# A change to a kernel

A Trainium2 kernel in raw Bass. Each change is traced through the code before it is run; then its result is given, and at the end why.

## The inputs

From the reference program:

~~~python
kernel_name = 'mk_flamingo_gated_d2_seqx_r8_e08ac3'
~~~

The reference program's inputs, by name, type and shape:

~~~text
x: float32 [16, 64, 256]
ctx_2048: float32 [16, 64, 256]
mask_Bx1xSxS_fk0: float32 [16, 1, 64, 64]
g_xattn: float32 [2]
g_ffn: float32 [2]
L0_xattn_Wq: float32 [256, 256]
L0_xattn_Wk: float32 [256, 256]
L0_xattn_Wv: float32 [256, 256]
L0_xattn_Wo: float32 [256, 256]
L0_xattn_gate: float32 [1, 32, 1, 1]
L0_ffn_wg: float32 [256, 8]
L0_ffn_W: float32 [8, 256, 256]
L0_ffn_b: float32 [8, 256]
L1_xattn_w: float32 [256]
L1_xattn_u: float32 [256]
L1_ffn_w_gate: float32 [8, 256]
L1_ffn_w1: float32 [8, 704, 256]
L1_ffn_w2: float32 [8, 256, 704]
L1_ffn_w3: float32 [8, 704, 256]
~~~

## The kernel

This version passes the check below. Parts that the changes do not touch are left out, as marked.

~~~python
import math
from contextlib import ExitStack
import concourse.bass as bass
from concourse import mybir
F32 = mybir.dt.float32
F32R = mybir.dt.float32r
I32 = mybir.dt.int32
BF16 = mybir.dt.bfloat16
ALU = mybir.AluOpType
ACT = mybir.ActivationFunctionType
AX = mybir.AxisListType
B, S, HID, H = 16, 64, 256, 32
D = HID // H
P = 128
BT = 2
NT = B // BT
T1 = NT - 2
KT = HID // P
# ... lines 19 to 30 left out
C_HM = 160
# ... lines 32 to 48 left out
I = 704
# ... lines 50 to 56 left out
def build(nc, A, out, H4):
# ... lines 58 to 64 left out
    with ctx:
# ... lines 66 to 71 left out
        def sb(name, shape, dt=F32):
            return front.enter_context(nc.sbuf_tensor(name, shape, dt))
        def mid(name, shape, dt=F32):
            return middle.enter_context(nc.sbuf_tensor(name, shape, dt))
        def at(name, shape, dt=F32):
# ... lines 77 to 79 left out
        def sem(name):
            return ctx.enter_context(nc.semaphore(name))
# ... lines 82 to 84 left out
        CN = keep("CN", [P, C_N])
# ... lines 86 to 98 left out
        MK = mid("MK", [P, B, S])
# ... lines 100 to 102 left out
        HC = mid("HC", [P, KT, BT, P])
        qw = mid("qw", [P, HID])
        kw = mid("kw", [P, BT, HID])
        qt = mid("qt", [P, HID])
        qt2 = mid("qt2", [P, HID])
        qr = mid("qr", [P, G, 2, HG * D])
        kt1 = mid("kt1", [P, BT, HID])
        kt2 = mid("kt2", [P, BT, HID])
        kr = mid("kr", [P, BT, G, 2, HG * D])
        qs = mid("qs", [P, G, BT, S], F32R)
        Vx0 = mid("Vx0", [P, H, BT, 2, D + 1])
        Qx0 = mid("Qx0", [P, G, BT, HG, S], F32R)
        Kh0 = mid("Kh0", [P, BT, G, P], F32R)
        Kl0 = mid("Kl0", [P, BT, G, P], F32R)
        mk20 = mid("mk20", [P, BT, P], F32R)
        mhalf = sb("mhalf", [P, 1])
        st = sb("st", [P, 4, 6])
        mv = sb("mv", [P, 4, 2])
        rstd = sb("rstd", [P, 4, 2])
        wg1 = sb("wg1", [P, KT, NE])
# ... lines 123 to 128 stand in the diff
        thg = sb("thg", [P, H])
        lg = sb("lg", [P, 6, 8])
        comb = sb("comb", [P, E0])
        CT = sb("CT", [P, KT, B * S])
        h3 = sb("h3", [P, HID])
        kk = sb("kk", [P, KT * BT, S])
        Op = sb("Op", [P, KT * BT, S + 1])
        dd = sb("dd", [P, KT, BT * S])
        AR = sb("AR", [P, 2, 2, KT, BT * S])
        EX = sb("EX", [P, 2, KT, BT * S])
        VE = sb("VE", [P, 2, 2, KT * BT, S])
        PQ = sb("PQ", [P, 2, KT * BT, S + 1])
        ND = sb("ND", [P, 2, KT * BT, S])
        yy = sb("yy", [P, KT, BT * S])
        b0 = sb("b0", [E0, HID])
        wg0 = sb("wg0", [P, KT, E0])
        h2 = sb("h2", [P, HID])
        h2T = sb("h2T", [P, KT, P])
        combT = sb("combT", [E0, P])
        h2h = sb("h2h", [P, KT, P], F32R)
        h2l = sb("h2l", [P, KT, P], F32R)
        w0h = sb("w0h", [P, KT, E0, HID], F32R)
        w0l = sb("w0l", [P, KT, E0, HID], F32R)
# ... lines 152 to 158 left out
        mk2 = [mk20, at("mk21", [P, BT, P], F32R)]
# ... lines 160 to 168 left out
        w0_raw = ((0, 0, E0, Pt[:, :, :, :, :].rearrange("p g h b s -> p (g h b s)").rearrange("p (e n) -> p e n", n=HID)),
                  (1, 0, E0 // 2, AR[:, :, :, :, :].rearrange("p a i c s -> p (a i c s)").rearrange("p (e n) -> p e n", n=HID)),
                  (1, E0 // 2, E0 // 2, VE[:, :, :, :, :].rearrange("p i j c s -> p (i j c s)").rearrange("p (e n) -> p e n", n=HID)))
# ... lines 172 to 238 left out
        ld_const, ld_x0, ld_x, ld_gate, ld_proj, ld_attn, ld_ffn = (sem(n) for n in ("ld_const", "ld_x0", "ld_x", "ld_gate", "ld_proj", "ld_attn", "ld_ffn"))
        zeroed, mrow_zero, half_in, prep, prep_act = sem("zeroed"), sem("mrow_zero"), sem("half_in"), sem("prep"), sem("prep_act")
        ln_sync = [sem(f"ln{i}_sync") for i in range(4)]
        gate_step = sem("gate_step")
        held = sem("held")
        ln_eps = [sem(f"ln{i}_eps") for i in range(4)]
        ln_stat = [sem(f"ln{i}_stat") for i in range(4)]
        ln_rstd = [sem(f"ln{i}_rstd") for i in range(4)]
        ln_done = [sem(f"ln{i}_done") for i in range(4)]
        hnT, hc_self, hc_ctx = sem("hnT"), sem("hc_self"), sem("hc_ctx")
        q_in, k_in = sem("q_in"), sem("k_in")
        q_mm, kv_mm, q_rot, k_rot, v_in = sem("q_mm"), sem("kv_mm"), sem("q_rot"), sem("k_rot"), sem("v_in")
        qT, kT, q_hi, k_hi, q_lo, k_lo = sem("qT"), sem("kT"), sem("q_hi"), sem("k_hi"), sem("q_lo"), sem("k_lo")
        qx, mk_in = sem("qx"), sem("mk_in")
        s_mm, s_max, mT, m_hi, m_lo, m_row = sem("s_mm"), sem("s_max"), sem("mT"), sem("m_hi"), sem("m_lo"), sem("m_row")
        t_mm, p_exp, pv_mm, o_in, ao_in = sem("t_mm"), sem("p_exp"), sem("pv_mm"), sem("o_in"), sem("ao_in")
        aoT_mm, aoT_in, wo_mm, x1_in = sem("aoT_mm"), sem("aoT_in"), sem("wo_mm"), sem("x1_in")
        h2T_mm, h2T_in, lg_mm, l_max, l_exp, comb_in = (sem(n) for n in ("h2T_mm", "h2T_in", "lg_mm", "l_max", "l_exp", "comb_in"))
        combT_mm, combT_in, e_mm, e_add = sem("combT_mm"), sem("combT_in"), sem("e_mm"), sem("e_add")
        h3T_mm, kk_in, arg_in, dec_exp, ev_in = sem("h3T_mm"), sem("kk_in"), sem("arg_in"), sem("dec_exp"), sem("ev_in")
        y_in, yT_mm, x3_in = sem("y_in"), sem("yT_mm"), sem("x3_in")
        h4T_mm, h4T_in, rl_mm, rl_in, x_out = sem("h4T_mm"), sem("h4T_in"), sem("rl_mm"), sem("rl_in"), sem("x_out")
        rope_step, heads_step, mix_step, wkv_step, mk_hi = (sem(n) for n in ("rope_step", "heads_step", "mix_step", "wkv_step", "mk_hi"))
        ld_w, ld_e13, ld_e2 = sem("ld_w"), [sem(f"ld_e13{i}") for i in range(2)], [sem(f"ld_e2{i}") for i in range(2)]
        h4_out, h4_late, x_late, z_out, zr = sem("h4_out"), sem("h4_late"), sem("x_late"), sem("z_out"), sem("zr")
# ... lines 264 to 269 stand in the diff
        routeb, valw_in, tw_mm, wts_in = sem("routeb"), sem("valw_in"), sem("tw_mm"), sem("wts_in")
        idx_cp, xT_mm, xT_in, up_mm, silu, h_in = (sem(n) for n in ("idx_cp", "xT_mm", "xT_in", "up_mm", "silu", "h_in"))
        gathered = [sem(f"gathered{i}") for i in range(2)]
        hT_mm, hT_in_a, hT_in_v, y_mm, y_sc, added, idx_cp2 = (sem(n) for n in ("hT_mm", "hT_in_a", "hT_in_v", "y_mm", "y_sc", "added", "idx_cp2"))
        block = ctx.enter_context(nc.Block())
        def after(eng, s, t, per, n):
            if isinstance(t, int):
                if t * per + n > 0:
                    eng.wait_ge(s, t * per + n)
            else:
                eng.wait_ge(s, t * per + n)
        def over_tiles(eng, body):
            body(0, 0, False, False, True)
            body(1, 1, False, True, True)
            with eng.Fori(1, NT // 2 - 1) as pair:
                body(pair * 2, 0, True, True, True)
                body(pair * 2 + 1, 1, True, True, True)
            body(NT - 2, 0, True, True, True)
            body(NT - 1, 1, True, True, False)
        def wkv_products(eng, u):
            after(eng, dec_exp, u, 3, 3)
            v = CT[:, :, bass.ts(u, P)]
            for i in range(2):
                eng.tensor_tensor(VE[:, i, 0, :, :].rearrange("p (c b) s -> p c (b s)", c=KT),
# ... lines 294 to 300 stand in the diff
            after(eng, ev_in, u, 2, 2)
            for j in range(2):
                after(eng, nd_mul, u, 2, j + 1)
                eng.tensor_tensor(ND[:, j, :, :], ND[:, j, :, :], VE[:, 1, j, :, :], ALU.add).then_inc(nd_sum, 1)
        def two_on(t, nxt):
            return nxt and not (isinstance(t, int) and t == NT - 2)
        class Chain:
            def __init__(self, eng, s, t, per, n=0):
                self.eng, self.s, self.t, self.per, self.n = eng, s, t, per, n
            def __call__(self, ins):
                self.n += 1
                ins.then_inc(self.s, 1)
                self.eng.wait_ge(self.s, self.t * self.per + self.n)
            def end(self):
                assert self.n == self.per, self.n
        @block.sync
        def _(sp):
            sp.dma_start(X[:, 0, :], x_rows[:, 0, :]).then_inc(ld_x0, 16)
            sp.dma_start(CN[:, :], A["const"]).then_inc(ld_const, 16)
            for name, dst in (("Wq", wq), ("Wkv", wkv)):
                sp.dma_start(dst[:, :, :], A[name].rearrange("(c p) n -> p c n", p=P)).then_inc(ld_proj, 16)
            sp.dma_start(CT[:, :, :], ctxT).then_inc(ld_proj, 16)
            for half in range(2):
                sp.dma_start(MK[half * S:(half + 1) * S, :, :], mask_rows).then_inc(ld_attn, 16)
            sp.dma_start(wo[:, :, :], A["Wo"].rearrange("(c p) n -> p c n", p=P)).then_inc(ld_attn, 16)
            sp.dma_start(X[:, 1:NT, :], x_rows[:, 1:NT, :]).then_inc(ld_x, 16)
            sp.dma_start(wc[:, :], A["wdec"]).then_inc(ld_ffn, 16)
            sp.dma_start(uc[:, :], A["u"]).then_inc(ld_ffn, 16)
# ... lines 329 to 355 left out
            def early13(j):
# ... lines 357 to 360 left out
                sp.dma_start(e13[j % 2][:, :, :, :].rearrange("p c q n -> p (c q n)"),
                             w_rows[:, bass.ts(e, 1), 0:KT * 4 * IH].rearrange("p o n -> p (o n)")).then_inc(ld_e13[j % 2], 16)
            def early2(j):
                e = sp.value_load(ej1[0:1, j:j + 1], min_val=0, max_val=NE - 1)
                after(sp, y_mm, j - 2, 1, 1)
                sp.dma_start(e2[j % 2][:, :, :].rearrange("p i n -> p (i n)"),
                             w_rows[:, bass.ts(e, 1), KT * 4 * IH:WE].rearrange("p o n -> p (o n)")).then_inc(ld_e2[j % 2], 16)
# ... lines 368 to 388 left out
            early2(4)
            sp.wait_ge(rl_in, NT)
            sp.wait_ge(up_mm, 4 * 4)
            resident(0)
            sp.wait_ge(z_out, 16)
            sp.wait_ge(added, 16 * NJ)
        @block.gpsimd
        def _(pool):
            pool.memset(mhalf[:, :], -0.5).then_inc(half_in, 1)
            pool.wait_ge(half_in, 1)
            def rstd_of(n, t):
                after(pool, ln_stat[n], t, 1, 1)
                pool.sem_inc(held, 1)
                pool.tensor_scalar_add(rstd[:, n, 0:1], mv[:, n, 1:2], EPS).then_inc(ln_eps[n], 1)
                after(pool, ln_eps[n], t, 1, 1)
                pool.tensor_tensor(rstd[:, n, 1:2], rstd[:, n, 0:1], mhalf[:, :], ALU.pow).then_inc(ln_rstd[n], 1)
            def ctx_of(t):
                after(pool, kv_mm, t - 1, BT, BT)
                for c in range(KT):
                    pool.tensor_copy(HC[:, c, :, S:P], CT[:, c, bass.ts(t, P)].rearrange("p (b k) -> p b k", b=BT)).then_inc(hc_ctx, 1)
# ... lines 409 to 414 stand in the diff
                    pool.tensor_tensor(w0l[:, c, e:e + n, :], raw, w0h[:, c, e:e + n, :].bitcast(F32), ALU.subtract).then_inc(w0_lo, 1)
            def low_h2(u, follows=False):
                after(pool, h2_hi, u, 1, 1)
                after(pool, h2T_in, u, 1, 1)
                if follows:
                    after(pool, q_rot, u + 2, 1, 1)
                pool.tensor_tensor(h2l[:, :, :], h2T[:, :, :], h2h[:, :, :].bitcast(F32), ALU.subtract).then_inc(h2_lo, 1)
            rstd_of(0, 0)
            pool.memset(mrow[:, :, :].bitcast(F32), 0.0).then_inc(mrow_zero, 1)
            pool.wait_ge(zeroed, 10)
            pool.wait_ge(ld_const, 16)
            pool.wait_ge(ld_proj, 16 * 3)
            ctx_of(0)
            pool.wait_ge(ld_attn, 16 * 3)
            mask_of(0, 0)
            rstd_of(0, 1)
            def tile(t, par, prev2, prev, nxt):
                if nxt:
                    ctx_of(t + 1)
                    mask_of(t + 1, 1 - par)
# ... lines 435 to 449 left out
            def gather(j, par):
                after(pool, xT_mm, j - 2, 1, 1)
                if isinstance(j, int) and j < N1:
                    pool.sem_inc(held, 1)
                    pool.indirect_dma_start(xg[par][:, :], None, H4[0:T1 * P, :], bass.IndirectOffsetOnAxis(ap=gi1[:, j:j + 1], axis=0)).then_inc(gathered[par], 16)
                elif isinstance(j, int) and j == N1:
                    pool.sem_inc(held, 1)
                    pool.indirect_dma_start(xg[par][:, :], None, H4, bass.IndirectOffsetOnAxis(ap=gi[:, 0:1], axis=0)).then_inc(gathered[par], 16)
                else:
                    pool.tensor_copy(idx_in[par][:, :], gi[:, bass.ts(j - N1, 1)]).then_inc(idx_cp, 1)
                    after(pool, idx_cp, j - N1 - 1, 1, 1)
                    pool.sem_inc(held, 1)
                    pool.indirect_dma_start(xg[par][:, :], None, H4, bass.IndirectOffsetOnAxis(ap=idx_in[par][:, :], axis=0)).then_inc(gathered[par], 16)
            def add(j):
# ... lines 464 to 466 left out
                else:
                    pool.tensor_copy(idx_out[:, :], si[:, bass.ts(j - N1, 1)]).then_inc(idx_cp2, 1)
# ... lines 469 to 472 left out
                pool.indirect_dma_start(rows, bass.IndirectOffsetOnAxis(ap=at_rows, axis=0), ys[:, :], None,
# ... lines 474 to 512 left out
        def _(act):
            def copy(dst, src, scale=1.0):
                return act.activation(dst, src, ACT.Copy, scale=scale)
# ... lines 516 to 542 left out
            def spread(t, par):
                after(act, q_lo, t, 1, 1)
                after(act, t_mm, t - 2, 8, 8)
                for h in range(HG):
                    act.activation(Qx[par][:, :, :, h, :], qs[:, :, :, :].bitcast(F32), ACT.Copy,
                                   scale=CN[:, C_HM + h:C_HM + h + 1]).then_inc(qx, 1)
# ... lines 549 to 557 left out
            def attend(t, g):
                for b in range(BT):
                    after(act, t_mm, t, 8, 2 * g + b + 1)
                    if b == 0:
                        if g >= 2:
                            after(act, pv_mm, t, G, g - 1)
                        else:
                            after(act, pv_mm, t - 1, G, g + G - 1)
                    act.activation(Pt[:, g % 2, :, b, :], ((bc, ba)[b] if g == 0 else bt[b])[:, :].rearrange("p (h q) -> p h q", h=HG),
                                   ACT.Exp).then_inc(p_exp, 1)
# ... lines 568 to 571 left out
                copy(Oc[:, g * HG:(g + 1) * HG, :, :], bo[:, 0:HG * VW].rearrange("p (h s d) -> p h s d", h=HG, s=2)).then_inc(o_in, 1)
            def evac_ao(t, o=bc):
                after(act, aoT_mm, t, 1, 1)
                copy(aoT[:, :, :], o[:, 0:KT * P].rearrange("p (c n) -> p c n", c=KT)).then_inc(aoT_in, 1)
            def evac_h2(u):
                after(act, h2T_mm, u, 1, 1)
                copy(h2T[:, :, :], bt[0][:, 0:KT * P].rearrange("p (c n) -> p c n", c=KT)).then_inc(h2T_in, 1)
            def high_h2(u):
                copy(h2h[:, :, :], bt[0][:, 0:KT * P].rearrange("p (c n) -> p c n", c=KT)).then_inc(h2_hi, 1)
            def high_w0():
                act.wait_ge(ld_ffn, 16 * 8)
                for c, e, n, raw in w0_raw:
                    copy(w0h[:, c, e:e + n, :], raw).then_inc(w0_hi, 1)
            def gate(u):
                after(act, l_max, u, 1, 1)
                act.activation(lg[:, 1, :], lg[:, 3, :], ACT.Exp, bias=lg[:, 0, 1:2],
                               accum_out=lg[:, 0, 2:3]).then_inc(l_exp, 1)
            def evac_comb(u):
                after(act, combT_mm, u, 1, 1)
                copy(combT[:, :], bt[1][0:E0, P:2 * P]).then_inc(combT_in, 1)
# ... lines 592 to 603 stand in the diff
            def store_x(u):
                act.wait_ge(x3_in, u + 1)
                act.dma_start(out_rows[:, u, :], X[:, u, :]).then_inc(x_late, 16)
            def store_h4(u):
                act.wait_ge(ln_done[3], u + 1)
                act.dma_start(H4_rows[:, u, :], h4[u % 2][:, :]).then_inc(h4_late, 16)
            def router(u, o=bs[1]):
                after(act, rl_mm, u, 1, 1)
                copy(LG[:, u, :], o[:, HID:HID + NE]).then_inc(rl_in, 1)
            evac_hn(0)
            evac_q(0)
            act.wait_ge(zeroed, 10)
            for b in range(BT):
                evac_v(0, 0, b)
            evac_qT(0)
            evac_kT(0, 0)
            act.wait_ge(ld_const, 16)
            spread(0, 0)
            high_w0()
            def tile(t, par, prev2, prev, nxt):
# ... lines 624 to 633 left out
                if prev:
                    gate(t - 1)
                if nxt:
                    evac_qT(t + 1)
                    evac_v(t + 1, 1 - par, 1)
                if prev:
                    evac_comb(t - 1)
                if nxt:
                    spread(t + 1, 1 - par)
                if not prev:
                    act.wait_ge(w0_lo, 1)
                attend(t, 0)
                if prev2:
                    evac_h4(t - 2)
                attend(t, 1)
                heads_out(t, 0)
                if prev2:
                    router(t - 2)
                if prev:
                    evac_kk(t - 1)
# ... lines 654 to 666 stand in the diff
                after(act, xT_mm, j, 1, 1)
                after(act, up_mm, j - 1, 4, 4)
                copy(xgT[:, :, :], o[:, at:at + KT * P].rearrange("p (c n) -> p c n", c=KT)).then_inc(xT_in, 1)
            def h_turned(j):
                after(act, hT_mm, j, 2, 1)
                after(act, y_mm, j - 1, 1, 1)
                copy(hT[:, 0:4, :], bb[:, :].rearrange("p (i n) -> p i n", i=4)).then_inc(hT_in_a, 1)
            def gates(j, i):
                after(act, up_mm, j, 4, 2 * i + 1)
                after(act, h_in, j - 1, 2, i + 1)
                act.activation(sg[:, i, :], bs[0][:, 0:IH], ACT.Silu).then_inc(silu, 1)
            def scaled(j):
                after(act, y_mm, j, 1, 1)
                after(act, added, j - 1, 16, 16)
                if isinstance(j, int) and j < N1:
                    if j == 0:
                        act.wait_ge(wts1_in, 1)
                    weight = tb1[:, j:j + 1]
                else:
                    weight = tb[:, bass.ts(j - N1, 1)]
                act.activation(ys[:, :], bo[:, 0:HID], ACT.Copy, scale=weight).then_inc(y_sc, 1)
            u = NT - 1
            evac_ao(u, bt[1])
            rows_in(0, bo, HID)
            gates(0, 0)
            evac_h2(u)
            high_h2(u)
            gate(u)
            gates(0, 1)
            rows_in(1, bo, HID)
            evac_comb(u)
            h_turned(0)
# ... lines 699 to 704 stand in the diff
            store_x(u - 1)
            store_h4(u - 1)
            rows_in(2, bo, HID)
            evac_h4(u - 1, bt[1])
            gates(2, 0)
            router(u - 1, bt[1])
            gates(2, 1)
            store_x(u)
            scaled(1)
            store_h4(u)
            evac_h4(u, bt[1])
            router(u, bt[1])
            h_turned(2)
            rows_in(3, bo, HID)
            gates(3, 0)
            gates(3, 1)
            scaled(2)
            h_turned(3)
            rows_in(4, bo, HID)
            gates(4, 0)
# ... lines 725 to 746 left out
        def _(dve):
            dve.memset(ys[:, :], 0.0).then_inc(zr, 1)
            for i in range(2):
                dve.memset(Vx[i][:, :, :, :, :], 0.0).then_inc(zeroed, 1)
                dve.memset(mk2[i][:, :, :].bitcast(F32), 0.0).then_inc(zeroed, 1)
            dve.memset(Op[:, :, 0:1], NEG_INF).then_inc(zeroed, 1)
# ... lines 753 to 759 left out
            def ln_apply(n, t, par=0):
# ... lines 761 to 764 left out
                dve.tensor_scalar((hn, h2, h3, h4[par])[n][:, :], X[:, t, :], mv[:, n, 0:1], rstd[:, n, 1:2],
                                  ALU.subtract, ALU.mult).then_inc(ln_done[n], 1)
# ... lines 767 to 777 left out
                return dve.tensor_tensor(z[:, :, h:D], v[:, :, 0:h], bc3(CN[:, sin + h:sin + D], h), ALU.mult)
            def rotate_q(t):
                link = Chain(dve, rope_step, t, 1 + BT)
                after(dve, q_in, t, 1, 1)
                link(rope(qw[:, :], C_COSQ, C_SINQ, qt[:, :], qt2[:, :]))
                after(dve, qT, t - 1, 1, 1)
                dve.tensor_tensor(qr[:, :, :, :], twice(qt[:, :]), twice(qt2[:, :]), ALU.add).then_inc(q_rot, 1)
            def rotate_k(t, b):
                link = Chain(dve, rope_step, t, 1 + BT, 1 + b)
                after(dve, k_in, t, BT, b + 1)
                link(rope(kw[:, b, :], C_COSK, C_SINK, kt1[:, b, :], kt2[:, b, :]))
                after(dve, kT, t - 1, BT, BT)
                dve.tensor_tensor(kr[:, b, :, :, :], twice(kt1[:, b, :]), twice(kt2[:, b, :]), ALU.add).then_inc(k_rot, 1)
            def low_q(t):
                after(dve, q_hi, t, 1, 1)
                after(dve, qx, t - 1, HG, HG)
                dve.tensor_tensor(qs[S:P, :, :, :], bb[S:P, :].rearrange("p (g b s) -> p g b s", g=G, b=BT),
                                  qs[S:P, :, :, :].bitcast(F32), ALU.subtract).then_inc(q_lo, 1)
            def low_k(t, par):
                after(dve, t_mm, t - 2, 8, 8)
                for b in range(BT):
# ... lines 799 to 808 stand in the diff
                    after(dve, s_mm, t, 8, n + 1)
                    if n == 0:
                        after(dve, mT, t - 1, 1, 1)
                    dve.tensor_reduce(mx[:, b, :, g, :].rearrange("p s n -> p n s"),
                                      bs[n % 2][:, :].rearrange("p (n s k) -> p n s k", n=NP, s=2),
                                      AX.X, ALU.max).then_inc(s_max, 1)
            def shift_low(t):
                after(dve, m_row, t - 1, BT * 64, BT * 64)
                after(dve, m_hi, t, 1, 1)
                dve.scalar_tensor_tensor(mhl[:, 1, :], bs[0][0:2 * H, 0:P], -1.0, mhl[:, 0, :].bitcast(F32),
                                         ALU.mult, ALU.subtract).then_inc(m_lo, 1)
            def heads(t, part):
                r = (slice(0, H - HG), slice(H - HG, H))[part]
                n = r.stop - r.start
                link = Chain(dve, heads_step, t, 6, 3 * part)
                after(dve, o_in, t, G, (3, 4)[part])
                link(dve.reciprocal(rec[:, r, :], Oc[:, r, :, D]))
                link(dve.tensor_tensor(rec[:, r, 1], rec[:, r, 1], thg[:, r], ALU.mult))
                for s in range(2):
                    ins = dve.tensor_tensor(On[:, s, r, :], Oc[:, r, s, 0:D],
                                            rec[:, r, s:s + 1].to_broadcast([P, n, D]), ALU.mult)
                link(ins)
# ... lines 831 to 837 left out
            def gate(u):
                link = Chain(dve, mix_step, u, 5 + E0)
                after(dve, lg_mm, u, 1, 1)
                l = lg[:, 3, :]
                link(dve.tensor_copy(l, bt[1][:, 0:E0]))
                link(dve.tensor_reduce(lg[:, 0, 0:1], l, AX.X, ALU.max))
                dve.tensor_scalar(lg[:, 0, 1:2], lg[:, 0, 0:1], -1.0, None, ALU.mult).then_inc(l_max, 1)
                link(dve.scalar_tensor_tensor(lg[:, 2, :], l, lg[:, 0, 0:1], CN[:, C_EV:C_EV + 8], ALU.is_equal, ALU.mult))
                link(dve.tensor_reduce(lg[:, 0, 3:4], lg[:, 2, :], AX.X, ALU.max))
                after(dve, l_exp, u, 1, 1)
                dve.reciprocal(lg[:, 0, 4:5], lg[:, 0, 2:3]).then_inc(gate_step, 1)
                after(dve, gate_step, u, 1, 1)
                link(dve.tensor_scalar(lg[:, 0, 5:6], lg[:, 0, 4:5], tg[:, 1:2], None, ALU.mult))
                after(dve, combT_mm, u - 1, 1, 1)
                dve.tensor_scalar(comb[:, :], lg[:, 2, :], lg[:, 0, 3:4], lg[:, 0, 5:6], ALU.is_equal, ALU.mult).then_inc(comb_in, 1)
                assert link.n == 5
            def mix(u, n):
                link = Chain(dve, mix_step, u, 5 + E0, 5 + 2 * n)
                if n == 0:
                    after(dve, comb_in, u, 1, 1)
                after(dve, e_mm, u, 5, n + 1)
                for j in range(2):
                    e = 2 * n + j
                    link(dve.scalar_tensor_tensor(X[:, u, :], bt[n % 2][:, j * HID:(j + 1) * HID], comb[:, e:e + 1],
                                                  X[:, u, :], ALU.mult, ALU.add))
            def mix_bias(u, o=bo):
                after(dve, e_mm, u, 5, 5)
                dve.tensor_tensor(X[:, u, :], o[:, 0:HID], X[:, u, :], ALU.add).then_inc(e_add, 1)
                after(dve, e_add, u, 1, 1)
# ... lines 867 to 886 stand in the diff
                    dve.tensor_tensor_scan(PQ[:, 1, i, 1:S + 1], EX[:, 0, c, b * S:(b + 1) * S], VE[:, 0, 1, i, :], 0.0, ALU.mult, ALU.add)
                after(dve, ev_in, u, 2, 1)
                for i in range(KT * BT):
                    c, b = i // BT, i % BT
# ... lines 891 to 897 stand in the diff
            def wkv_out(u):
                dve.tensor_tensor(yy[:, :, :], flat(ND[:, 0, :, :]), flat(ND[:, 1, :, :]), ALU.mult).then_inc(y_in, 1)
            def residual3(u, o=bs[1]):
                after(dve, yT_mm, u, 1, 1)
                dve.scalar_tensor_tensor(X[:, u, :], o[:, 0:HID], tg[:, 2:3], X[:, u, :], ALU.mult, ALU.add).then_inc(x3_in, 1)
                after(dve, x3_in, u, 1, 1)
            n_r = [0]
            def step(ins):
                n_r[0] += 1
                ins.then_inc(route_step, 1)
                dve.wait_ge(route_step, n_r[0])
            def cols(ap, n, k):
                return ap.rearrange("p (n o) -> p n o", o=1).to_broadcast([P, n, k])
            def rows(ap, n, k):
                return ap.rearrange("p (o k) -> p o k", o=1).to_broadcast([P, n, k])
            def select(t0, t1):
                n, ts = t1 - t0, slice(t0, t1)
                dve.wait_ge(rl_in, t1)
                step(dve.tensor_scalar(li[:, ts, :], LG[:, ts, :], Q_IN, None, ALU.mult))
                step(dve.tensor_copy(sc[:, ts, :], li[:, ts, :]))
                step(dve.tensor_reduce(small[:, 0, ts], sc[:, ts, :], AX.X, ALU.max))
                step(dve.tensor_tensor(sc[:, ts, :], sc[:, ts, :], cols(small[:, 0, ts], n, NE), ALU.subtract))
                step(dve.scalar_tensor_tensor(key[:, ts, :], sc[:, ts, :], LUT_MIN, rows(CN[:, C_EV8:C_EV8 + NE], n, NE), ALU.max, ALU.add))
                step(dve.tensor_reduce(small[:, 1, ts], key[:, ts, :], AX.X, ALU.max))
                step(dve.tensor_tensor(oh[:, 0, ts, :], key[:, ts, :], cols(small[:, 1, ts], n, NE), ALU.is_equal))
                step(dve.scalar_tensor_tensor(key2[:, ts, :], oh[:, 0, ts, :], -1.0e5, key[:, ts, :], ALU.mult, ALU.add))
                step(dve.tensor_reduce(small[:, 2, ts], key2[:, ts, :], AX.X, ALU.max))
                mark, done = (used1[:, :, :], used1_in) if t0 == 0 else (used[:, :, ts], used_in)
                dve.tensor_tensor(mark.rearrange("p e t -> p t e"), key[:, ts, :], cols(small[:, 2, ts], n, NE), ALU.is_ge).then_inc(done, 1)
# ... lines 927 to 933 left out
                step(dve.tensor_tensor(oh[:, 1, ts, :], key2[:, ts, :], cols(small[:, 2, ts], n, NE), ALU.is_equal))
            def early_ranks():
# ... lines 936 to 943 left out
                step(dve.tensor_tensor(ex1[:, 2, :], ex1[:, 1, :], ex1[:, 0, :], ALU.subtract))
# ... lines 945 to 954 left out
                step(dve.tensor_scalar(jb1[:, :], slot1[:, :], (P - 1) / 2, 1.0 / P, ALU.subtract, ALU.mult))
                step(dve.tensor_scalar(jt1[:, :], jb1[:, :], ROUND, ROUND, ALU.add, ALU.subtract))
# ... lines 957 to 972 left out
            def weigh(t0, t1):
                ts = slice(t0, t1)
                step(dve.tensor_scalar(sc[:, ts, :], sc[:, ts, :], LUT_MIN, None, ALU.max))
                step(dve.tensor_tensor(tmp[:, 0, ts, :], oh[:, 1, ts, :], sc[:, ts, :], ALU.mult))
                step(dve.tensor_reduce(small[:, 3, ts], tmp[:, 0, ts, :], AX.X, ALU.add))
# ... lines 978 to 981 left out
                step(dve.tensor_scalar(small[:, 5, ts], small[:, 4, ts], Q_OUT, None, ALU.add))
                step(dve.reciprocal(small[:, 6, ts], small[:, 5, ts]))
                step(dve.tensor_scalar(small[:, 7, ts], small[:, 6, ts], tg[:, 3:4], None, ALU.mult))
                dve.tensor_scalar(wts[:, 0, ts], small[:, 7, ts], Q_OUT, None, ALU.mult)
                step(dve.tensor_tensor(wts[:, 1, ts], small[:, 7, ts], small[:, 4, ts], ALU.mult))
            def split(t0, t1):
                ts = slice(t0, t1)
                step(dve.tensor_copy(wp[:, 0, :, ts], wts[:, :, ts]))
                step(dve.tensor_tensor(wr[:, 0, :, ts], wts[:, :, ts], wp[:, 0, :, ts], ALU.subtract))
                step(dve.tensor_copy(wp[:, 1, :, ts], wr[:, 0, :, ts]))
                step(dve.tensor_tensor(wr[:, 1, :, ts], wr[:, 0, :, ts], wp[:, 1, :, ts], ALU.subtract))
                step(dve.tensor_copy(wp[:, 2, :, ts], wr[:, 1, :, ts]))
# ... lines 994 to 1005 left out
            def ranks():
# ... lines 1007 to 1012 left out
                step(dve.tensor_tensor(ex[:, 2, :], ex[:, 1, :], ex[:, 0, :], ALU.subtract))
# ... lines 1014 to 1018 left out
                step(dve.tensor_scalar(jb[:, :], slot[:, :], (P - 1) / 2, 1.0 / P, ALU.subtract, ALU.mult))
                step(dve.tensor_scalar(jt[:, :], jb[:, :], ROUND, ROUND, ALU.add, ALU.subtract))
# ... lines 1021 to 1060 left out
            ln_stats(0, 0)
            ln_apply(0, 0)
            dve.wait_ge(zeroed, 6)
            for i in range(2):
                dve.memset(Vx[i][0:S, :, :, 0, D:D + 1], 1.0).then_inc(zeroed, 1)
                dve.memset(Vx[i][S:P, :, :, 1, D:D + 1], 1.0).then_inc(zeroed, 1)
            dve.wait_ge(ld_const, 16)
            dve.tensor_tensor(Idup[:, 0:S], CN[:, C_ID:C_ID + S], CN[:, C_ID + S:C_ID + P], ALU.add).then_inc(prep, 1)
            dve.tensor_tensor(Idup[:, S:P], CN[:, C_ID:C_ID + S], CN[:, C_ID + S:C_ID + P], ALU.add).then_inc(prep, 1)
            dve.tensor_copy(Lm[:, :], CN[:, C_ONE:C_ONE + P]).then_inc(prep, 1)
            dve.tensor_copy(posb[:, :], CN[:, C_POS:C_POS + P]).then_inc(routeb, 1)
            dve.tensor_copy(trib[:, :], CN[:, C_TRI:C_TRI + P]).then_inc(routeb, 1)
            dve.tensor_copy(ttb[:, :], CN[:, C_TT:C_TT + TOPK * NT]).then_inc(routeb, 1)
            dve.tensor_copy(ttb1[:, :], CN[:, C_TT1:C_TT1 + TOPK * T1]).then_inc(routeb, 1)
            dve.tensor_copy(idb[:, :], ident).then_inc(routeb, 1)
            dve.memset(onesb[:, :], 1.0).then_inc(routeb, 1)
            dve.wait_ge(prep, 3)
            rotate_q(0)
            for b in range(BT):
                rotate_k(0, b)
# ... lines 1081 to 1087 stand in the diff
            dve.wait_ge(ld_ffn, 16 * 8)
# ... lines 1089 to 1095 stand in the diff
                if prev:
                    heads(u, 0)
                maxima(t, range(3, 4))
                if prev:
                    heads(u, 1)
                maxima(t, range(4, 6))
                if prev:
                    residual1(u)
                    ln_stats(1, u)
                maxima(t, range(6, 7))
                if prev:
                    ln_apply(1, u)
                maxima(t, range(7, 8))
                if nxt:
                    rotate_q(t + 1)
                shift_low(t)
                if prev:
                    gate(u)
                if prev2:
                    wkv_inverse(w)
                if prev2:
                    wkv_out(w)
                if nxt:
                    low_q(t + 1)
                if prev:
                    mix(u, 0)
                    mix(u, 1)
                if prev2:
                    residual3(w)
                    ln_stats(3, w)
                if prev:
                    mix(u, 2)
                if prev2:
                    ln_apply(3, w, par)
                if prev:
                    mix(u, 3)
                    mix_bias(u)
                    ln_stats(2, u)
                if nxt:
                    rotate_k(t + 1, 0)
                if prev:
# ... lines 1137 to 1143 stand in the diff
                    dve.wait_ge(routeb, 6)
                    select(0, T1)
                    early_ranks()
                    early_rows()
                if prev:
                    wkv_args(u)
                if nxt:
                    low_k(t + 1, 1 - par)
                if two_on(t, nxt):
                    ln_apply(0, t + 2)
# ... lines 1154 to 1162 stand in the diff
            early_table()
            heads(u, 1)
            dve.memset(hh[:, I:IT * P], 0.0).then_inc(zr, 1)
            dve.wait_ge(zr, 2)
            wkv_scans(w)
            residual1(u)
            ln_stats(1, u)
            gates(0, 0)
            ln_apply(1, u)
            weigh(0, T1)
            gate(u)
            gates(0, 1)
            wkv_inverse(w)
            wkv_out(w)
            mix(u, 0)
            split(0, T1)
            mix(u, 1)
            early_weights()
            mix(u, 2)
            mix(u, 3)
# ... lines 1183 to 1230 left out
        def _(pe):
# ... lines 1232 to 1272 left out
            def row_scores(t, par, units):
                for n in units:
                    g, b = n // BT, n % BT
                    if n == 0:
                        after(pe, mk_in, t, 1, 1)
# ... lines 1278 to 1292 left out
                    pe.matmul(o[:, :].rearrange("p (n k) -> p n k", n=NP)[:, :, 0:S], Idup[:, :],
                              mk2[par][:, b, 0:S].rearrange("p (o k) -> p o k", o=1).to_broadcast([P, NP, S]),
# ... lines 1295 to 1299 left out
            def attend(t, par, g, prev, nxt):
                for b in range(BT):
                    if g == 0:
                        after(pe, k_lo, t, BT, BT)
                        if nxt:
                            after(pe, v_in, t + 1, 4, 2 * b + 2)
                            after(pe, k_in, t + 1, BT, b + 1)
                        else:
                            after(pe, (aoT_in, x1_in)[b], t - 1, 1, 1)
                    elif g == 1:
                        after(pe, p_exp, t - 1, 8, 8)
                        if prev:
                            after(pe, mix_step, t - 1, 5 + E0, 5 + E0 - 2 * (1 - b))
                    else:
                        after(pe, p_exp, t, 8, 2 * g + b - 1)
                    o = (bc, ba)[b] if g == 0 else bt[b]
                    q = Qx[par][:, g, b, :, :]
                    pe.matmul(o[:, :], Kl[par][:, b, g, :], q, start=True, stop=False)
                    pe.matmul(o[:, :], Kh[par][:, b, g, :], q, start=False, stop=False)
                    pe.matmul(o[:, :], mk2[par][:, b, :], Idup[:, 0:S].rearrange("p (o q) -> p o q", o=1).to_broadcast([P, HG, S]),
                              start=False, stop=False)
                    if g == 0:
                        after(pe, m_row, t, BT * 64, BT * 64)
                    pe.matmul(o[:, :], Lm[:, :], mrow[:, b, g * 512:(g + 1) * 512], start=False, stop=True).then_inc(t_mm, 1)
# ... lines 1324 to 1447 left out
            def expert(j):
                return pe.value_load(ej[0:1, bass.ts(j - N1, 1)], min_val=0, max_val=NE - 1)
# ... lines 1450 to 1460 left out
            def up(j, e):
                after(pe, xT_in, j, 1, 1)
                for i in range(2):
                    up_half(j, i, lambda c, q: w13[:, bass.ts(e, 1), c, q, :].rearrange("p o n -> p (o n)"))
# ... lines 1465 to 1486 left out
            def down(j, e):
                down_of(j, lambda k, i: w2[0:k, bass.ts(e, 1), i, :].rearrange("p o n -> p (o n)"))
# ... lines 1489 to 1498 left out
            pe.wait_ge(prep, 3)
# ... lines 1500 to 1504 left out
            def tile(t, par, prev2, prev, nxt):
# ... lines 1506 to 1536 left out
                attend(t, par, 0, prev, nxt)
                if prev2:
                    turn_h4(t - 2, par)
                attend(t, par, 1, prev, nxt)
# ... lines 1541 to 1547 left out
                attend(t, par, 2, prev, nxt)
# ... lines 1549 to 1553 left out
                attend(t, par, 3, prev, nxt)
# ... lines 1555 to 1639 left out
def constants():
# ... lines 1641 to 1648 left out
    scale = np.float32(1 / math.sqrt(D))
    c[:, C_COSQ:C_COSQ + D] = np.tile(cos * scale, (2, 1))
    c[:, C_SINQ:C_SINQ + D] = np.tile(sin * scale, (2, 1))
# ... lines 1652 to 1701 left out
~~~

## The check

Each version is built for the chip and then run in the instruction-level simulator with its race detector on. The run must end, and the outputs must be finite and agree with the reference within bounds. A version can fail by a data race, a semaphore race, a deadlock, NaN or inf, wrong values, a read of memory that it has not written, or a refusal by the build. The simulator fills memory that was never written with NaN and refuses most reads of bytes that still belong to an earlier tile.

## Change 1, to the kernel above

~~~diff
--- before.py
+++ after.py
@@ -123,6 +123,7 @@
         h4T = sb("h4T", [P, KT, P])
         wc = sb("wc", [P, KT])
         uc = sb("uc", [P, KT])
+        nwc = sb("nwc", [P, KT])
         nuc = sb("nuc", [P, KT])
         gts = sb("gts", [P, 4])
         hgr = sb("hgr", [P, H])
@@ -264,6 +265,7 @@
         used1_in, rk1_mm, val1_in, oh1_in, tb1_mm, route1, e1_of = (sem(n) for n in ("used1_in", "rk1_mm", "val1_in", "oh1_in", "tb1_mm", "route1", "e1_of"))
         valw1_in, tw1_mm, wts1_in = sem("valw1_in"), sem("tw1_mm"), sem("wts1_in")
         route_step, rk_mm, tb_mm, route, e_of = sem("route_step"), sem("rk_mm"), sem("tb_mm"), sem("route"), sem("e_of")
+        clamped = sem("clamped")
         nd_mul, nd_sum = sem("nd_mul"), sem("nd_sum")
         w0_hi, w0_lo, h2_hi, h2_lo = sem("w0_hi"), sem("w0_lo"), sem("h2_hi"), sem("h2_lo")
         used_in, val_in, oh_in = sem("used_in"), sem("val_in"), sem("oh_in")
@@ -294,7 +296,7 @@
                                   VE[:, i, 1, :, :].rearrange("p (c b) s -> p c (b s)", c=KT), v,
                                   ALU.mult).then_inc(ev_in, 1)
         def wkv_sums(eng, u):
-            after(eng, wkv_step, u, 4, 3)
+            after(eng, wkv_step, u, 3, 2)
             for j in range(2):
                 eng.tensor_tensor(ND[:, j, :, :], PQ[:, j, :, 0:S], EX[:, 1, :, :].rearrange("p c (b s) -> p (c b) s", b=BT),
                                   ALU.mult).then_inc(nd_mul, 1)
@@ -409,6 +411,10 @@
             def mask_of(t, par):
                 after(pool, t_mm, t - 2, 8, 8)
                 pool.tensor_copy(mk2[par][:, :, 0:S], MK[:, bass.ts(t, BT), :]).then_inc(mk_hi, 1)
+                after(pool, mk_hi, t, 1, 1)
+                pool.tensor_tensor(mk2[par][S:P, :, 0:S], MK[S:P, bass.ts(t, BT), :], mk2[par][S:P, :, 0:S].bitcast(F32),
+                                   ALU.subtract).then_inc(mk_in, 1)
+                after(pool, mk_in, t, 1, 1)
             def low_w0():
                 for i, (c, e, n, raw) in enumerate(w0_raw):
                     pool.wait_ge(w0_hi, i + 1)
@@ -592,12 +598,19 @@
             def evac_kk(u, o=bs[0]):
                 after(act, h3T_mm, u, 1, 1)
                 copy(kk[:, :, :], o[:, 0:KT * P].rearrange("p (c s) -> p c s", c=KT * BT)).then_inc(kk_in, 1)
+            def clamp(u):
+                after(act, arg_in, u, 1, 1)
+                after(act, dec_exp, u - 1, 3, 3)
+                for c in range(KT):
+                    for i, col, neg in ((0, wc, nwc), (1, nuc, uc)):
+                        act.activation(AR[:, 0, i, c, :], dd[:, c, :], ACT.Relu, scale=-1.0, bias=neg[:, c:c + 1])
+                        ins = act.activation(AR[:, 1, i, c, :], dd[:, c, :], ACT.Relu, bias=col[:, c:c + 1])
+                ins.then_inc(clamped, 1)
             def decay(u):
-                after(act, arg_in, u, 1, 1)
-                act.activation(EX[:, :, :, :], AR[:, 0, :, :, :], ACT.Exp).then_inc(dec_exp, 1)
+                after(act, clamped, u, 1, 1)
+                act.activation(EX[:, :, :, :], AR[:, 0, :, :, :], ACT.Exp, scale=-1.0).then_inc(dec_exp, 1)
                 for i in range(2):
-                    act.activation(VE[:, i, 1, :, :].rearrange("p (c b) s -> p c (b s)", c=KT), AR[:, 1, i, :, :], ACT.Exp,
-                                   scale=-1.0).then_inc(dec_exp, 1)
+                    act.activation(VE[:, i, 1, :, :].rearrange("p (c b) s -> p c (b s)", c=KT), AR[:, 1, i, :, :], ACT.Exp, scale=-1.0).then_inc(dec_exp, 1)
             def evac_h4(u, o=bs[1]):
                 after(act, h4T_mm, u, 1, 1)
                 copy(h4T[:, :, :], o[:, 0:KT * P].rearrange("p (c n) -> p c n", c=KT)).then_inc(h4T_in, 1)
@@ -654,13 +667,16 @@
                 if nxt:
                     evac_kT(t + 1, 1 - par)
                 attend(t, 2)
+                if prev and nxt:
+                    clamp(t - 1)
                 heads_out(t, 1)
-                attend(t, 3)
                 if prev and nxt:
                     decay(t - 1)
+                attend(t, 3)
                 heads_out(t, 2)
                 heads_out(t, 3)
                 if prev and not nxt:
+                    clamp(t - 1)
                     decay(t - 1)
             over_tiles(act, tile)
             def rows_in(j, o=ba, at=0):
@@ -699,6 +715,7 @@
             evac_kk(u, bt[0])
             gates(1, 0)
             scaled(0)
+            clamp(u)
             decay(u)
             gates(1, 1)
             h_turned(1)
@@ -799,10 +816,6 @@
                     after(dve, k_hi, t, BT, b + 1)
                     dve.tensor_tensor(Kl[par][:, b, :, :], (bc, ba)[b][:, :].rearrange("p (g k) -> p g k", g=G),
                                       Kh[par][:, b, :, :].bitcast(F32), ALU.subtract).then_inc(k_lo, 1)
-            def mask_low(t, par):
-                after(dve, mk_hi, t, 1, 1)
-                dve.tensor_tensor(mk2[par][S:P, :, 0:S], MK[S:P, bass.ts(t, BT), :], mk2[par][S:P, :, 0:S].bitcast(F32),
-                                  ALU.subtract).then_inc(mk_in, 1)
             def maxima(t, units):
                 for n in units:
                     g, b = n // BT, n % BT
@@ -867,20 +880,16 @@
             def flat(ap):
                 return ap.rearrange("p (c b) s -> p c (b s)", c=KT)
             def wkv_args(u):
-                link = Chain(dve, wkv_step, u, 4)
+                link = Chain(dve, wkv_step, u, 3)
                 after(dve, kk_in, u, 1, 1)
                 for i in range(KT * BT):
                     ins = dve.tensor_tensor_scan(Op[:, i, 1:S + 1], wc[:, i // BT:i // BT + 1].to_broadcast([P, S]), kk[:, i, :],
                                                  NEG_INF, ALU.add, ALU.max)
                 link(ins)
-                link(dve.tensor_tensor(dd[:, :, :].rearrange("p c (b s) -> p (c b) s", b=BT), Op[:, :, 0:S], kk[:, :, :], ALU.subtract))
-                for c in range(KT):
-                    for i, col in ((0, wc), (1, nuc)):
-                        dve.tensor_scalar(AR[:, 0, i, c, :], dd[:, c, :], col[:, c:c + 1], 0.0, ALU.add, ALU.min)
-                        ins = dve.tensor_scalar(AR[:, 1, i, c, :], dd[:, c, :], col[:, c:c + 1], 0.0, ALU.add, ALU.max)
-                ins.then_inc(arg_in, 1)
+                after(dve, clamped, u - 1, 1, 1)
+                dve.tensor_tensor(dd[:, :, :].rearrange("p c (b s) -> p (c b) s", b=BT), Op[:, :, 0:S], kk[:, :, :], ALU.subtract).then_inc(arg_in, 1)
             def wkv_scans(u):
-                link = Chain(dve, wkv_step, u, 4, 2)
+                link = Chain(dve, wkv_step, u, 3, 1)
                 after(dve, dec_exp, u, 3, 3)
                 for i in range(KT * BT):
                     c, b = i // BT, i % BT
@@ -891,7 +900,7 @@
                     ins = dve.tensor_tensor_scan(PQ[:, 0, i, 1:S + 1], EX[:, 0, c, b * S:(b + 1) * S], VE[:, 0, 0, i, :], 0.0, ALU.mult, ALU.add)
                 link(ins)
             def wkv_inverse(u):
-                link = Chain(dve, wkv_step, u, 4, 3)
+                link = Chain(dve, wkv_step, u, 3, 2)
                 after(dve, nd_sum, u, 2, 2)
                 link(dve.reciprocal(ND[:, 1, :, :], ND[:, 1, :, :]))
                 link.end()
@@ -1081,7 +1090,6 @@
             low_q(0)
             low_k(0, 0)
             dve.wait_ge(ld_attn, 16 * 3)
-            mask_low(0, 0)
             maxima(0, range(2))
             dve.wait_ge(ld_x, 16)
             dve.wait_ge(prep_act, 2)
@@ -1089,7 +1097,8 @@
             ln_stats(0, 1)
             ln_apply(0, 1)
             dve.tensor_scalar(nuc[:, :], uc[:, :], -1.0, None, ALU.mult).then_inc(prep, 1)
-            dve.wait_ge(prep, 4)
+            dve.tensor_scalar(nwc[:, :], wc[:, :], -1.0, None, ALU.mult).then_inc(prep, 1)
+            dve.wait_ge(prep, 5)
             def tile(t, par, prev2, prev, nxt):
                 u, w = t - 1, t - 2
                 maxima(t, range(2, 3))
@@ -1137,7 +1146,6 @@
                     ln_apply(2, u)
                 if nxt:
                     rotate_k(t + 1, 1)
-                    mask_low(t + 1, 1 - par)
                 if two_on(t, nxt):
                     ln_stats(0, t + 2)
                 if not nxt:
@@ -1154,9 +1162,11 @@
                 if prev2:
                     after(dve, h4_out, w, 16, 16)
                 if nxt:
-                    maxima(t + 1, range(2))
+                    maxima(t + 1, range(1))
                 if prev and nxt:
                     wkv_scans(u)
+                if nxt:
+                    maxima(t + 1, range(1, 2))
             over_tiles(dve, tile)
             u, w = NT - 1, NT - 2
             heads(u, 0)
~~~

### Trace

1. Hunks in order.
   - `nwc` [P, KT], 8 bytes per partition.
   - Semaphore `clamped`.
   - `wkv_sums` now waits `wkv_step` with period 3, value 2.
   - Pool `mask_of` takes over the low half of `mk2` and the `mk_in` increment.
   - ACT gains `clamp`, which writes `AR` from `dd`; `decay` waits `clamped` and negates inside `Exp`.
   - In the ACT tile, `clamp` follows attend 2, and `decay` moves ahead of attend 3. The drain also gains a `clamp`.
   - DVE loses `mask_low`. `wkv_args` has one link plus the `dd` write. Chain periods go from 4 to 3.
   - `nwc` is formed and the `prep` wait becomes 5. `maxima(t + 1, …)` is split around `wkv_scans`.

2. Are the clamp values the same? The old argument was min(dd+col, 0) with col `wc` or `nuc`. The new `AR[:, 0]` is Relu(-dd+neg), with neg `nwc` for `wc` and `uc` for `nuc = -uc`. That equals -min(dd+col, 0), and `decay` restores the sign with `scale=-1.0`. `AR[:, 1]` is Relu(dd+col), read with scale -1 as before. The first column, `NEG_INF`, gives a large positive Relu, whose negated Exp is 0. The Trainium skill's ScalarE page states ACTIVATE is func(scale·in+bias) with a [P,1] pointer bias allowed, so the operands are legal; relu is in every table set.

3. Is `nwc` written before it is read? DVE increments `prep` three times, waits 3, then adds `nuc` (4) and `nwc` (5) and waits 5 before any tile. ACT reads it after `after(act, arg_in, u, 1, 1)`, and `arg_in` comes from DVE behind that wait. `wc` and `uc` arrive under `ld_ffn`; DVE waits `16 * 8`, and so does ACT in `high_w0`. Both columns are formed after that wait.

4. Chain counts for `wkv_step`.
   - u=0: the args link reaches 1; the scans Chain starts at n=1 and waits 2; the inverse starts at 2 and waits 3, and `end()` sees 3 == 3.
   - u=1: args 4, scans 5, inverse 6.
   - Order in tile t is inverse(t-2), args(t-1), scans(t-1), so the value climbs 3(u-1)+3, 3u+1, 3u+2 on one engine.
   - Pool's `wkv_sums` waits 3u+2, the scans link, as 4u+3 was.
   - In the drain, scans(NT-2) and inverse(NT-2) follow the args of the last tile. The position of args(NT-1) is left out.

5. `dd` and `Op` hazards. The `dd` write reads `Op` behind the link. Can clamp(u) still be reading `dd` when args(u+1) rewrites it? `after(dve, clamped, u - 1, 1, 1)` stands before the write; for u=0 the threshold is 0 and no wait is emitted. Only the last of the eight activations increments, but ScalarE's queue is strict FIFO by the skill's tensor page, and the update fires at completion of the last. The next `Op` scan overwrites what the unlinked `dd` operation read. DVE meanwhile ran scans(u) behind `dec_exp`, which follows `clamped`, which follows `arg_in`, so that read is finished. scans(NT-2) also precedes the drain's args in the wkv_step order.

6. `kk`: the `dd` operation reads it, and evac_kk(u+1) on ACT rewrites it. ACT passes clamp(u), which waits `arg_in`, before evac_kk(u+1). The order holds, in the last loop tile too, where clamp runs at the end.

7. `AR`, `EX` and `VE`. clamp(u) waits `dec_exp` 3u, so all reads of `AR` by decay(u-1) are complete; decay(u) waits `clamped` u+1 on its own engine, covering ACT read after write. Can decay overwrite `EX` or `VE` while Pool's `wkv_sums(u-1)` reads them? inverse(u-1) waits `nd_sum` 2u on DVE before args(u), so arg_in(u) and then clamped(u) carry that order to ACT.

8. `AR` also stages raw weights, read by ACT in `high_w0` and by Pool in `low_w0`. Does a Pool read survive until clamp(0)? ACT itself waits only `w0_lo` 1 in tile 0. The first clamp needs `arg_in`, then `kk_in`, which lies behind expert products using all of `w0l`. The PE lines that wait on `w0_lo` are left out; the old DVE write to `AR` hung from the same `kk_in`, and no printed line opens a shorter path.

9. Mask on Pool. The copy increments `mk_hi`, Pool waits t+1, then subtracts on partitions 64 to 127 and increments `mk_in`; PE still waits `mk_in` t+1. All three operands start at partition 64, each core works on its own 16 partitions, and the wait covers the in-place read. `mk2` reuse is guarded by `after(pool, t_mm, t - 2, 8, 8)`. `MK` is loaded before `mask_of(0, 0)` by `pool.wait_ge(ld_attn, 16 * 3)`, and the memsets are covered by `zeroed` 10. Removing `mask_low` drops a DVE wait on `mk_hi`; `low_k` carries its own `t_mm` wait, so that DVE write of `Kl` does not lean on it.

10. Can ACT's earlier clamp lock? In tile t it needs DVE to reach args(t-1), past mix, ln 2 and both rotate_k(t+1). args(t-1) needs ACT's evac_kk(t-1); evac_kT(t+1), which needs the rotated keys, also precedes attend 2. PE's attend 1 already waits `mix_step` of t-1, and attend 3 waits only `p_exp` 5 and 6, from groups 1 and 2. None of DVE's printed steps before args needs heads_out(t, 1) or attend(t, 3). In the last tile, select and the early ranks precede args, but clamp there sits after heads_out 3. decay, before attend 3, waits only on clamp, directly above heads_out(t, 1).

11. Can the split maxima lock? DVE now holds unit 1 of t+1 behind `dec_exp` and `ev_in` of t-1. ACT issues decay(t-1) before attend(t, 3), and neither needs `s_max` of unit 1. Pool's products need only `dec_exp`; its exact place is left out. Bank `bs[1]` stays occupied longer, but `s_max` still counts units in order, n=0 then n=1.

12. No fault has turned up. The riskiest new access is ACT writing `AR` and DVE rewriting `dd`, closed by `after(act, dec_exp, u - 1, 3, 3)` and `after(dve, clamped, u - 1, 1, 1)`. The remaining doubt is in the left-out Pool and PE lines. The forecast is that this version passes.

Verdict before the run: it passes the check (chance of passing: 85 in 100).

### Result

The version passed the check. It also gave the right result on a Trainium2 chip.

## Why change 1 passed

A near version failed with a data race:

~~~text
RaceCondition: Serialization hazard (Pool instruction with Q7 core 0 reading SBUF partitions 64-79 then Pool instruction with Q7 core 4 reading SBUF partitions 64-79): the earlier instruction is Pool instruction #19 and engine Pool is only synchronized with Pool instructions through #18 when the current instruction issues; two Q7 cores both reading, or both writing, the same 16 SBUF partitions at the same time can corrupt data and hang the Pool engine (seen on trn2 hardware). Make the Pool engine wait for the earlier instruction's completion before it issues the current one.
Earlier instruction:
[cut]
~~~

From that version to this one:

~~~diff
--- before.py
+++ after.py
@@ -415,4 +415,5 @@
                 pool.tensor_tensor(mk2[par][S:P, :, 0:S], MK[S:P, bass.ts(t, BT), :], mk2[par][S:P, :, 0:S].bitcast(F32),
                                    ALU.subtract).then_inc(mk_in, 1)
+                after(pool, mk_in, t, 1, 1)
             def low_w0():
                 for i, (c, e, n, raw) in enumerate(w0_raw):
~~~

The place where this could most easily have broken is Pool's new subtract in `mask_of`, whose operands start at `S`, partition 64. Counted from that start, core 0 serves partitions 64-79. In a Pool instruction on all 128 partitions, core 4 serves them.

Before the subtract, `after(pool, mk_hi, t, 1, 1)` waits for the full-height copy. After it, `after(pool, mk_in, t, 1, 1)` waits for the subtract before Pool goes on.

The near version lacks only that last line. Its message reports Q7 core 0 reading partitions 64-79, then core 4 reading the same ones, with Pool synchronized only through #18 when #19 is the earlier instruction. The listing of the two instructions is cut. Instruction #19 fits the subtract, whose reads of `MK` and `mk2` begin at 64, and the one added wait, on the semaphore that the subtract raises, removes the report. The later reader is a Pool instruction in which core 4 serves 64-79, as in one that starts at partition 0; which one it is cannot be read from the printed lines.

The core map (core 0 on partitions 64-79) and the demand for a wait both come from the message; the skill's GPSIMD page also says consecutive Pool instructions are no barrier between cores. The passing version additionally gave the right result on a chip.

The trace in hindsight. The forecast was right, but the trace missed the deciding risk.

Step 9 is false in "each core works on its own 16 partitions": from start 64, core 0 reads 64-79, which core 4 reads in a full-height instruction. It weighed the wait before the subtract and never closed the hazard after it.

Step 10 is false in "from groups 1 and 2": `p_exp` rises by two per group, so 5 and 6 both come from group 2. Its conclusion stands, because attend 2 still precedes `clamp`.

Step 12 is false in calling the `AR` and `dd` writes the riskiest new access: the deciding one was Pool's subtract, in lines that were printed.

Steps 4, 8, 10 and 11 rested partly on left-out lines. The pass settles in the simulator their doubts about the drain's args, the `AR` staging, the earlier clamp and the place of Pool's products.

To carry over. When a Pool instruction on a partition slice is added among full-height ones, count Q7 cores from each operand's start partition, and check for a completion wait both before and after it.
